# A change to a kernel

A Trainium2 kernel in raw Bass. Each change is traced through the code before it is run; then its result is given, and at the end why.

## The inputs

From the reference program:

~~~python
kernel_name = 'mk_hybrid_d2_jaxref_r8_0ae144'
~~~

The reference program's inputs, by name, type and shape:

~~~text
L0_attn_a_hidden_states: float32 [8, 256, 256]
L0_attn_a_Wq: float32 [2048, 256]
L0_attn_a_Wk: float32 [2048, 256]
L0_attn_a_Wv: float32 [2048, 256]
L0_attn_a_Wg: float32 [2048, 256]
L0_attn_a_Wo: float32 [256, 2048]
L0_attn_a_Ws1: float32 [16, 256]
L0_attn_a_Ws2: float32 [1024, 16]
L0_attn_a_bs2: float32 [1024]
L0_attn_a_g_norm_weight: float32 [128]
L0_attn_b_norm_w: float32 [256]
L0_attn_b_in_proj_w: float32 [3072, 256]
L0_attn_b_in_proj_b: float32 [3072]
L0_attn_b_conv_w: float32 [1536, 1, 4]
L0_attn_b_conv_b: float32 [1536]
L0_attn_b_x_proj_w: float32 [3096, 1536]
L0_attn_b_x_proj_b: float32 [3096]
L0_attn_b_A_log: float32 [24]
L0_attn_b_log2_alpha_base: float32 [24]
L0_attn_b_log2_beta: float32 [24]
L0_attn_b_surprise_ema: float32 [24]
L0_attn_b_out_proj_w: float32 [256, 1536]
L0_attn_b_out_proj_b: float32 [256]
L0_attn_b_res_gate: float32 [1]
L0_ffn_w_gate_up: float32 [2048, 256]
L0_ffn_w_proj: float32 [256, 1024]
L1_attn_a_qkv: float32 [256, 768]
L1_attn_a_o_proj: float32 [256, 256]
L1_attn_a_gamma: float32 [256]
L1_attn_a_beta: float32 [256]
L1_attn_b_w_q: float32 [256, 2048]
L1_attn_b_w_kv: float32 [256, 1024]
L1_attn_b_w_dense: float32 [2048, 256]
L1_ffn_gate_w: float32 [64, 256]
L1_ffn_w1: float32 [64, 176, 256]
L1_ffn_w2: float32 [64, 256, 176]
L1_ffn_w3: float32 [64, 176, 256]
L1_ffn_sw1: float32 [352, 256]
L1_ffn_sw2: float32 [256, 352]
L1_ffn_sw3: float32 [352, 256]
~~~

## The kernel

This version passes the check below. Parts that the changes do not touch are left out, as marked.

~~~python
from contextlib import ExitStack
import concourse.bass as bass
from concourse import mybir
F32 = mybir.dt.float32
BF16 = mybir.dt.bfloat16
F32R = mybir.dt.float32r
U32 = mybir.dt.uint32
I32 = mybir.dt.int32
ALU = mybir.AluOpType
ACT = mybir.ActivationFunctionType
AX = mybir.AxisListType
P = 128
BATCH, SEQ, D = 8, 256, 256
TILES = BATCH * SEQ // P
KD = D // P
TPB = SEQ // P
EPS_LN = 1e-5
EPS_F32 = 1.1920929e-07
def ds(i, n):
# ... lines 20 to 26 stand in the diff
        return self.n
    def wait(self, n):
        self.engine.wait_ge(self.sem, self.base + n)
# ... lines 30 to 49 stand in the diff
    def __init__(self, nc, layer):
        self.nc, self.layer, self.stack, self.sems = nc, layer, ExitStack(), []
    def __enter__(self):
        return self
    def __exit__(self, *e):
        if self.sems:
            self.nc.clear_and_free_semaphores(self.sems)
# ... lines 57 to 69 left out
class Shared:
    def __init__(self, s):
        self.x = s.sb("x", [P, TILES, D])
        self.xT = s.sb("xT", [P, KD, TILES * P])
# ... lines 74 to 76 left out
        self.minus_half = s.sb("minus_half", [P, TILES])
        self.ssm_norm_w, self.gamma, self.beta = (s.sb(n, [P, KD]) for n in ("ssm_norm_w", "gamma", "beta"))
def setup_block(nc, g, a, x_in, load=None):
    with Scope(nc, "setup") as s:
        loaded, made, own = s.sem("x_loaded"), s.sem("constants_made"), s.sem("pool_steps")
        with nc.Block() as block:
            @block.sync
            def _(sp):
                for h in range(4):
                    t = slice(h * TILES // 4, (h + 1) * TILES // 4)
# ... lines 87 to 94 left out
            def _(pool):
# ... lines 96 to 99 left out
                nc.gpsimd.affine_select(out=g.ident[:], in_=g.ident[:], compare_op=ALU.not_equal, fill=1.0,
                                        base=0, pattern=[[-1, P]], channel_multiplier=1).then_inc(made, 1)
                nc.gpsimd.affine_select(out=g.upper[:], in_=g.ones[:], compare_op=ALU.is_ge, fill=0.0,
                                        base=0, pattern=[[1, P]], channel_multiplier=-1).then_inc(made, 1)
                pool.wait_ge(made, 2)
def norm_block(nc, g, layer, second=None, scale=None, bias=None, residual=False, keep=None, load=None, make=None):
    with Scope(nc, f"{layer}_norm") as s:
        stats = s.sb("stats", [P, TILES, 6])
        work = s.sb("work", [P, 8, TILES])
# ... lines 109 to 123 left out
        pool_works = residual or keep is not None
        with nc.Block() as block:
            @block.sync
            def _(sp):
                if load:
                    load(sp)
# ... lines 130 to 140 stand in the diff
                st.done(nc.vector.tensor_tensor(tmp2, stats[:, :, 2], stats[:, :, 5], ALU.add))
                st.mark(nc.vector.tensor_scalar(mean, mean, 0.5, None, ALU.mult))
                st.done(nc.vector.tensor_tensor(tmp, tmp, tmp, ALU.mult))
                st.done(nc.vector.scalar_tensor_tensor(out=tmp, in0=tmp, scalar=D / 4.0, in1=tmp2,
                                                       op0=ALU.mult, op1=ALU.add))
# ... lines 146 to 152 stand in the diff
                        if pool_works:
                            dve.wait_ge(added[i], r)
                        first = nc.vector.tensor_scalar(xn[i][:], g.x[:, ds(t, 1), :].rearrange("p a c -> p (a c)"),
                                                        mean[:, ds(t, 1)], rstd[:, ds(t, 1)],
                                                        ALU.subtract, ALU.mult)
                        if second is None:
                            first.then_inc(xn_ready[i], 1)
                        else:
                            first.then_inc(xn_half[i], 1)
# ... lines 162 to 167 stand in the diff
                    make(pool)
                pool.wait_ge(var_ready, 1)
                nc.gpsimd.tensor_tensor(rstd, ve, g.minus_half[:], ALU.pow).then_inc(rstd_ready, 1)
                if second is not None:
                    st = Steps(pool, pool_steps)
                    pool.wait_ge(rstd_ready, 1)
                    st.done(nc.gpsimd.tensor_tensor(ratio, rstd, rstd, ALU.mult))
                    st.done(nc.gpsimd.tensor_tensor(ratio, ratio, tmp, ALU.mult))
# ... lines 176 to 182 stand in the diff
                            if residual:
                                xt = g.x[:, ds(t, 1), :].rearrange("p a c -> p (a c)")
                                nc.gpsimd.tensor_tensor(xt, xt, xn[i][:], ALU.add).then_inc(added[i], 1)
# ... lines 186 to 201 stand in the diff
                    act.wait_ge(turned[i], r + 1)
                    if scale is None:
                        nc.scalar.activation(g.xT[:, :, ds((r * 2 + i) * P, P)], ps[i][:], ACT.Copy).then_inc(stored[i], KD)
                        return
                    for k in range(KD):
                        out = g.xT[:, k, ds((r * 2 + i) * P, P)]
# ... lines 208 to 211 left out
                with act.Fori(1, TILES // 2) as r:
                    for i in range(2):
                        keep(r, i)
                for i in range(2):
                    act.wait_ge(stored[i], KD * TILES // 2)
def wait(engine, sem, value):
    if not (isinstance(value, int) and value <= 0):
        engine.wait_ge(sem, value)
# ... lines 220 to 228 left out
def attn_a_layer(nc, g, a):
    with Scope(nc, "attn_a") as s:
# ... lines 231 to 234 left out
        s1 = s.sb("s1", [17, TILES * P])
# ... lines 236 to 293 left out
def attn_a_block(nc, g, a, s, w, wo, ws2, s1, cos, sin, mask, smask):
# ... lines 295 to 331 left out
        sems(n) for n in ("qvT_out", "qvT_kept", "w2_out", "w2_masked", "o_out", "oss_ready", "rstd_ready", "og_ready", "ogT_out", "ogT_kept"))
    oss_scaled = sems("oss_scaled")
    eps_o, eps_set = s.sb("eps_o", [P, TPB]), s.sem("eps_set")
    y_out, y_added, x_copied, x_half = (s.sem(n) for n in ("y_out", "y_added", "x_copied", "x_half"))
    dve_steps, act_steps = s.sem("dve_steps"), s.sem("act_steps")
    rounds = BATCH * PAIRS
# ... lines 338 to 350 stand in the diff
        step(rounds, 0, True, False, False)
    def head(n, u):
        return (n // BATCH) * 2 + u
    assert PAIR_W == BATCH * DA
    with nc.Block() as block:
        @block.sync
        def _(sp):
            def round_(n, p, tail, back, front):
                m, q = n + 1, 1 - p
                if front:
                    wait(sp, w_low, m - 1)
                    sp.dma_start(stage[q][:], a["w_qkvg"][:, ds(((m // BATCH + 1) % PAIRS) * PAIR_W + (m % BATCH) * DA, DA)]
                                 .rearrange("(k p) n -> p k n", p=P)).then_inc(w_staged[q], 16)
            run(sp, round_)
        @block.tensor
        def _(pe):
            mm, tr = nc.tensor.matmul, nc.tensor.transpose
            def round_(n, p, tail, back, front):
# ... lines 369 to 422 left out
                def turn_qv(u):
# ... lines 424 to 426 left out
                    elif tail:
# ... lines 428 to 651 left out
        def _(pool):
# ... lines 653 to 666 left out
            def round_(n, p, tail, back, front):
                m, q = n + 1, 1 - p
                def add_halves(u, t):
                    pool.wait_ge(roped[t][u], m + 1)
                    nc.gpsimd.tensor_tensor(m1[t][u][:], m1[t][u][:], m2[t][u][:], ALU.add).then_inc(added[t][u], 1)
                def rstd(u):
                    pool.wait_ge(oss_ready[u], n + 1)
                    nc.gpsimd.tensor_tensor(oss[u][:], oss[u][:], eps_o[:], ALU.add).then_inc(oss_scaled[u], 1)
                    pool.wait_ge(oss_scaled[u], n + 1)
                    nc.gpsimd.tensor_tensor(orstd[u][:], oss[u][:], g.minus_half[:, 0:TPB], ALU.pow).then_inc(rstd_ready[u], 1)
                if front and not (isinstance(n, int) and n + 2 >= rounds):
                    for u in two:
                        wait(pool, proj_out[1][u], m)
                    copy_x(n + 2, p)
                if front:
                    for t in range(TPB):
                        wait(pool, proj_out[t][1], m)
                    split_w(m, q)
                if front:
                    add_halves(0, 0)
                    add_halves(0, 1)
                    add_halves(1, 0)
                if back:
                    rstd(0)
                    rstd(1)
                if front:
                    add_halves(1, 1)
# ... lines 694 to 698 left out
GROUP = 64
def ternary_block(nc, g, layer, w_in, groups, rows, wT):
    width = w_in.shape[1]
    W = rows * width
    per = W // GROUP
    KW = width // P
    two = range(2)
    with Scope(nc, layer) as s:
        w32, wb, pos, sign, hat = ([s.sb(f"{n}{i}", [P, W], dt) for i in two] for n, dt in (
            ("w32_", F32), ("wb", BF16), ("magnitude", F32), ("sign", F32), ("hat", F32)))
        mag, scl32, thr = ([s.sb(f"{n}{i}", [P, per]) for i in two] for n in ("mag", "scl32_", "thr"))
        scl = [s.sb(f"scl{i}", [P, per], BF16) for i in two]
# ... lines 711 to 718 left out
        def spread(t):
            return t[:].unsqueeze(2).to_broadcast([P, per, GROUP])
# ... lines 721 to 791 left out
def ternary_ffn_block(nc, g, layer, guT, wpT, reloaded=None):
# ... lines 793 to 795 left out
    rounds = TOKENS // NT
    two = range(2)
    with Scope(nc, layer) as s:
# ... lines 799 to 812 left out
        with nc.Block() as block:
# ... lines 814 to 856 left out
                def round_(n, p, back, front):
                    m, q = n + 1, 1 - p
                    if not front:
                        return
                    for j in range(CH + 1):
                        if j < CH:
                            act.wait_ge(gateup_ready, m * CH + j + 1)
                            wait(act, h_ready, m * CH + j - 1)
                            nc.scalar.activation(th[j % 2][:], gate[j % 2][:], ACT.Tanh, scale=0.5).then_inc(tanh_ready, 1)
                        if j >= 1:
                            act.wait_ge(h_ready, m * CH + j)
                            if j == 1:
                                wait(act, y_ready, (m - 1) * NU)
                            nc.scalar.activation(hh[q][:, j - 1, :], h[(j - 1) % 2][:], ACT.Copy).then_inc(high_ready, 1)
                            wait(act, summed, m * (CH - 1) + (max(j - 3, 1) if j >= 3 else 0))
                            nc.scalar.activation(sq[(j - 1) % 2][:], h[(j - 1) % 2][:], ACT.Square).then_inc(squared, 1)
# ... lines 873 to 875 left out
                def round_(n, p, back, front):
                    m, q = n + 1, 1 - p
                    for j in range(CH):
                        if front and j:
                            pool.wait_ge(squared, m * CH + j + 1)
                            if j == 1:
                                wait(pool, ss_ready, m - 1)
                            else:
                                pool.wait_ge(summed, m * (CH - 1) + j - 1)
                            nc.gpsimd.tensor_tensor(acc[q][:], sq[0][:] if j == 1 else acc[q][:], sq[j % 2][:], ALU.add).then_inc(summed, 1)
                        if back and j == 3:
                            pool.wait_ge(ss_copied, n + 1)
                            for i in two:
                                wait(pool, y_added[i], n * 2)
                            nc.gpsimd.tensor_tensor(inv[:], ssum[:], g.minus_half[:, 0:NU], ALU.pow).then_inc(inv_ready, 1)
                pipelined(pool, rounds, round_)
            @block.vector
            def _(dve):
# ... lines 894 to 927 left out
                for i in two:
                    dve.wait_ge(y_added[i], TILES // 2)
# ... lines 930 to 949 left out
def conv_block(nc, g, a, s, xm, half):
# ... lines 951 to 968 left out
    carriers = [(s.sb(f"carrier{i}", [P, 1]), s.sem(f"carried{i}")) for i in two]
    dve_steps = s.sem("dve_steps")
    rounds = CM // 2
    with nc.Block() as block:
        @block.sync
        def _(sp):
# ... lines 975 to 987 stand in the diff
                        pe.wait_ge(ps_kept[i][t], r)
                        at = half * HT + t * NT
                        for k in range(KD):
# ... lines 991 to 1001 stand in the diff
                    for t in two:
                        act.wait_ge(ps_out[i][0] if t == 0 else mm_done[i], r + 1)
                        nc.scalar.activation(xp[i][:, 2 * t:2 * t + 2, PAD:], ps[i][t][:].rearrange("p (b n) -> p b n", b=2),
                                             ACT.Identity, bias=bias_now[i][:]).then_inc(ps_kept[i][t], 1)
                for i in two:
# ... lines 1007 to 1012 stand in the diff
                nc.gpsimd.memset(xp[i][:, :, 0:PAD], 0.0).then_inc(padded, 1)
            pool.wait_ge(small, 48)
            def copy_bias(r, i):
                wait(pool, conv_done[i], r)
                nc.gpsimd.tensor_copy(bias_now[i][:], bias[:, ds(r * 2 + i, 1)]).then_inc(bias_copied[i], 1)
            def split(r, i):
                high, low = (part[:, ds(r * 2 + i, 1), :].rearrange("p a c -> p (a c)") for part in xm)
                x = xg[i][:].rearrange("p b n -> p (b n)")
                pool.wait_ge(gated[i], r + 1)
                nc.gpsimd.tensor_copy(high, x).then_inc(high_done[i], 1)
                pool.wait_ge(high_done[i], r + 1)
                carry(nc, g, carriers[i], r)
# ... lines 1025 to 1035 stand in the diff
                pool.wait_ge(low_done[i], rounds)
        @block.vector
        def _(dve):
            st = Steps(dve, dve_steps)
            V = nc.vector
            dve.wait_ge(small, 48)
            st.mark(V.tensor_scalar(cw[:], cw[:], 0.5, None, ALU.mult))
# ... lines 1043 to 1052 left out
                                                 in1=acc[i][:], op0=ALU.mult, op1=ALU.add)
                    if j < PAD:
                        st.done(ins)
                    else:
                        ins.then_inc(conv_done[i], 1)
            def gate(r, i):
                dve.wait_ge(th_done[i], r + 1)
# ... lines 1060 to 1072 stand in the diff
    M2 = 2 * HM
    NT = 512
    w = s.sb("w", [P, CM, M2])
    b = s.sb("b", [M2, 1])
    hv = s.sb("head_values", [P, 4, HM])
    dmT = s.sb("dmT", [M2, HT])
# ... lines 1079 to 1161 left out
def scan_block(nc, g, a, s, xm, surprise, ab, half):
# ... lines 1163 to 1208 left out
    rounds = CM * HB
    def run(engine, step, per_round=None, steps=None):
        for n in range(-1, HB - 1):
            step(n, n % 2, n >= 1, n >= 0, True, n == HB - 2)
        with engine.Fori(1, CM) as c:
            if steps:
                steps.enter(c - 1, HB * per_round)
# ... lines 1216 to 1223 left out
    with nc.Block() as block:
        @block.sync
        def _(sp):
# ... lines 1227 to 1245 left out
            with sp.Fori(2, CM + 1) as c:
# ... lines 1247 to 1251 left out
        def _(pool):
# ... lines 1253 to 1262 left out
            def split_low(pair, k):
                pool.wait_ge(w_high[k], pair + 1)
                G.tensor_tensor(group(ws[1], k), group(wx, k), group(ws[0], k), ALU.subtract).then_inc(w_low[k], 1)
            def round_(n, p, tail, back, front, split):
# ... lines 1267 to 1287 left out
                if front and not (isinstance(n, int) and n + 2 >= rounds):
# ... lines 1289 to 1298 left out
        def _(pe):
            mm, tr = nc.tensor.matmul, nc.tensor.transpose
            pe.wait_ge(loaded, 5 * 16)
            def round_(n, p, tail, back, front, split):
                m, q = n + 1, 1 - p
                def project_bc(k):
# ... lines 1305 to 1314 left out
                    elif k % GS == GS - 1:
# ... lines 1316 to 1406 left out
        def _(act):
# ... lines 1408 to 1410 left out
            def split_high(pair, k, used, count):
                act.wait_ge(wx_loaded[k], (pair + 1) * 16)
# ... lines 1413 to 1416 left out
            def round_(n, p, tail, back, front, split):
                m, q = n + 1, 1 - p
                if tail:
                    act.wait_ge(yzT_out, n)
                    F(yzT[:], pY[:, 0:SEQ], ACT.Copy).then_inc(yzT_kept, 1)
                if back:
                    act.wait_ge(g_ready, n + 1)
                    F(q2[:], q1[:], ACT.Tanh).then_inc(gt_ready, 1)
                if split:
                    split_high(m // HB + 1, 0, wx_used[0], m + 1)
                if front:
                    act.wait_ge(z_kept, m + 1)
                    F(zth[:], zt[:], ACT.Tanh, scale=0.5).then_inc(z_tanh, 1)
                if split:
                    split_high(m // HB + 1, 1, wx_used[1], m + 1)
                if front:
                    act.wait_ge(bc_out, m + 1)
                    act.wait_ge(bias_copied, m + 1)
                    bias = [bias_now[q][:, h:h + 1] for h in range(2)]
                    st.mark(F(BC[q][:, 0, :], pBC[q][:, 0, :], ACT.Identity, bias=bias[0]))
                    F(BC[q][:, 1, :], pBC[q][:, 1, :], ACT.Identity, bias=bias[1]).then_inc(bc_kept, 1)
                    st.mark(F(sq[q][:, 0, :], pBC[q][:, 0, :], ACT.Square, bias=bias[0]))
                    F(sq[q][:, 1, :], pBC[q][:, 1, :], ACT.Square, bias=bias[1]).then_inc(bc_squared, 1)
                    act.wait_ge(xt_out, m + 1)
                    F(xt[q][:], pG[:], ACT.Copy).then_inc(xt_kept, 1)
                if split:
                    split_high(m // HB + 1, 2, bc_out, m + 1)
# ... lines 1444 to 1509 left out
def small_attn_layer(nc, g, a):
    with Scope(nc, "small") as s:
# ... lines 1512 to 1518 left out
        def make(pool):
            nc.gpsimd.memset(neg[:], 0.0).then_inc(made, 1)
            pool.wait_ge(made, 1)
            nc.gpsimd.affine_select(out=neg[:], in_=neg[:], compare_op=ALU.is_ge, fill=-1e30,
                                    base=0, pattern=[[-1, P]], channel_multiplier=1).then_inc(made, 1)
        norm_block(nc, g, "small", second=EPS_LN, scale=g.gamma, bias=g.beta, residual=True, load=load, make=make)
        small_attn_block(nc, g, s, wqkv, wo, neg, loaded, made)
def small_attn_block(nc, g, s, wqkv, wo, neg, loaded, made):
    two = range(2)
    def per(name, shape):
        return [s.sb(f"{name}{u}", shape) for u in two]
    xc = per("xc", [P, KD, SEQ])
    qkT = per("qkT", [P, 4, SEQ])
    v = per("v", [P, TPB, D])
    sm = per("sm", [P, 3, P])
    pr = per("pr", [P, 3, P])
    pT = per("pT", [P, 3, P])
    cT = per("cT", [P, KD, SEQ])
    nmax, esum, rs = (per(n, [P, TPB]) for n in ("nmax", "esum", "rs"))
# ... lines 1538 to 1542 left out
        return [s.sem(f"{name}{u}") for u in two]
    (x_copied, q_out, q_kept, k_out, k_kept, v_out, v_kept, s_out, s_masked, max_ready, exp_ready,
     pr_ready, pT_out, pT_kept, c_out, c_kept, y_out, y_added) = (sems(n) for n in (
         "x_copied", "q_out", "q_kept", "k_out", "k_kept", "v_out", "v_kept", "s_out", "s_masked", "max_ready",
         "exp_ready", "pr_ready", "pT_out", "pT_kept", "c_out", "c_kept", "y_out", "y_added"))
    dve_steps, act_steps = s.sem("dve_steps"), s.sem("act_steps")
    rounds = BATCH // 2
# ... lines 1550 to 1564 stand in the diff
                        for e in range(2):
                            for k in range(KD):
                                c = (2 * half + e) * P
                                last = mm(QK[u][:, e, :], wqkv[:, k, c:c + P], g.xT[:, k, ds((r * 2 + u) * SEQ, SEQ)],
                                          start=(k == 0), stop=(k == KD - 1))
                        last.then_inc(out[u], 1)
# ... lines 1571 to 1598 left out
                        last = mm(C[u][:, e, P:SEQ], v[u][:, 1, c], pT[u][:, 2, :], start=False, stop=True)
                    last.then_inc(c_out[u], 1)
                for u in two:
                    pe.wait_ge(c_kept[u], r + 1)
                    for t in range(TPB):
                        for e in range(2):
# ... lines 1605 to 1615 stand in the diff
                    F(qkT[u][:, 0:2, :], QK[u][:], ACT.Copy, scale=D ** -0.5).then_inc(q_kept[u], 1)
                    act.wait_ge(k_out[u], r + 1)
                    F(qkT[u][:, 2:4, :], QK[u][:], ACT.Copy).then_inc(k_kept[u], 1)
                    act.wait_ge(v_out[u], r + 1)
                    act.wait_ge(c_out[u], r)
                    F(v[u][:], V_[u][:], ACT.Copy).then_inc(v_kept[u], 1)
# ... lines 1622 to 1624 left out
                    F(pr[u][:, 1:3, :], sm[u][:, 1:3, :], ACT.Exp, bias=nmax[u][:, 1:2],
                      accum_out=esum[u][:, 1:2]).then_inc(exp_ready[u], 1)
                for u in two:
                    act.wait_ge(pT_out[u], r + 1)
                    F(pT[u][:], M[u][:], ACT.Copy).then_inc(pT_kept[u], 1)
                for u in two:
# ... lines 1631 to 1642 stand in the diff
                    st.mark(V.tensor_tensor(sm[u][:, 0, :], M[u][:, 0, :], neg[:], ALU.add))
                    st.mark(V.tensor_scalar(sm[u][:, 1, :], M[u][:, 1, :], 0.0, None, ALU.add))
                    st.done(V.tensor_tensor(sm[u][:, 2, :], M[u][:, 2, :], neg[:], ALU.add))
                    st.mark(V.tensor_reduce(nmax[u][:, 0:1], sm[u][:, 0, :], AX.X, ALU.max, negate=True))
                    V.tensor_reduce(nmax[u][:, 1:2], sm[u][:, 1:3, :], AX.XY, ALU.max, negate=True).then_inc(max_ready[u], 1)
                for u in two:
                    dve.wait_ge(exp_ready[u], r + 1)
                    st.done(V.reciprocal(rs[u][:], esum[u][:]))
                    st.mark(V.tensor_scalar(pr[u][:, 0, :], pr[u][:, 0, :], rs[u][:, 0:1], None, ALU.mult))
                    V.tensor_scalar(pr[u][:, 1:3, :], pr[u][:, 1:3, :], rs[u][:, 1:2], None, ALU.mult).then_inc(pr_ready[u], 1)
                for u in two:
                    dve.wait_ge(y_out[u], r + 1)
# ... lines 1655 to 1660 stand in the diff
HS = 2 * HE
TOKENS = BATCH * SEQ
SKIP = 65536.0
SUMS = 2
def moe_layer(nc, g, a, layer, dram):
    xn_rows, buf, x_rows = dram
    with Scope(nc, layer) as s:
# ... lines 1668 to 1670 left out
        with Scope(nc, f"{layer}_first") as f:
            xn = f.sb("xn", [P, TILES, D])
# ... lines 1673 to 1693 left out
def route_block(nc, g, a, layer, xn, xn_rows, x_rows, buf, weights):
    U = TILES // 2
    HU = U // 2
    two = range(2)
    with Scope(nc, layer) as s:
# ... lines 1699 to 1714 left out
        before = s.sb("before", [P, U + 1, NE])
# ... lines 1716 to 1727 left out
        with nc.Block() as block:
            @block.sync
            def _(sp):
# ... lines 1731 to 1735 left out
                for rows in x_rows[1:]:
                    sp.dma_start(rows.rearrange("(t p) d -> p t d", p=P), zrow[:].unsqueeze(1).to_broadcast([P, TILES + 1, D])).then_inc(stored, 16)
# ... lines 1738 to 1745 left out
            def _(pool):
# ... lines 1747 to 1753 left out
                G.affine_select(out=strict[:], in_=g.ones[:], compare_op=ALU.is_gt, fill=0.0, base=0,
                                pattern=[[1, P]], channel_multiplier=-1).then_inc(tables, 1)
                G.iota(iota_e[:], pattern=[[0, U], [1, NE]], base=0, channel_multiplier=0,
                       allow_small_or_imprecise_dtypes=True).then_inc(tables, 1)
                G.iota(tok[:], pattern=[[P, U]], base=0, channel_multiplier=1,
                       allow_small_or_imprecise_dtypes=True).then_inc(tables, 1)
                G.iota(empty[:, :, 0:1], pattern=[[1, CAP], [1, 1]], base=TOKENS, channel_multiplier=0,
# ... lines 1761 to 1769 left out
                pool.wait_ge(scattered, 16 * TILES * TOPK)
            @block.tensor
            def _(pe):
# ... lines 1773 to 1775 left out
                for r in two:
# ... lines 1777 to 1782 left out
                        pe.wait_ge(logits_kept, n + 1)
                        wait(pe, lt_kept, n)
                        for u in range(HU):
                            last = nc.tensor.transpose(Lt[:, u, :], lT[:, u * P:(u + 1) * P], g.ident[:])
                        last.then_inc(lt_out, 1)
                    pe.wait_ge(mask_ready, r + 1)
# ... lines 1789 to 1797 stand in the diff
                for r in two:
                    for h in two:
                        n = r * 2 + h
                        act.wait_ge(logits_out, n + 1)
                        wait(act, lt_out, n)
                        nc.scalar.activation(lT[0:NE, :], L[:], ACT.Copy).then_inc(logits_kept, 1)
                        act.wait_ge(lt_out, n + 1)
                        wait(act, exp_asked, r)
# ... lines 1806 to 1813 stand in the diff
                V = nc.vector
                dve.wait_ge(tables, 4)
                for r in two:
                    dve.wait_ge(lt_kept, 2 * r + 2)
                    st.done(V.tensor_reduce(nm[:], lg[:], AX.X, ALU.max))
                    V.tensor_tensor(e[:], lg[:], nm[:].unsqueeze(2).to_broadcast([P, U, NE]), ALU.subtract).then_inc(exp_asked, 1)
# ... lines 1820 to 1864 left out
                    st.mark(V.scalar_tensor_tensor(out=gsl[:], in0=topf[:, :, 0:TOPK], scalar=float(CAP), in1=pm[:],
                                                   op0=ALU.mult, op1=ALU.add))
                    st.wait(st.n)
                    st.done(V.scalar_tensor_tensor(out=ssl[:], in0=keepf[:], scalar=-SKIP, in1=gsl[:],
                                                   op0=ALU.mult, op1=ALU.add))
                    st.done(V.tensor_scalar(ssl[:], ssl[:], SKIP, None, ALU.add))
# ... lines 1871 to 1879 stand in the diff
        rows = s.sb("rows", [NE, CAP, 2])
        ps = s.ps("ps", [P, 2, NE])
        loaded, turned, kept = s.sem("loaded"), s.sem("turned"), s.sem("kept")
        with nc.Block() as block:
            @block.sync
            def _(sp):
# ... lines 1886 to 1898 left out
def shared_expert(nc, g, a, layer, s):
# ... lines 1900 to 1916 left out
    def gate_up(pe, c):
        pe.wait_ge(loaded, 64)
        for j, (at, size) in enumerate(parts):
            i = j % 2
            pe.wait_ge(h_ready, c * CH + (j - 1 if j >= 2 else 0))
            for bank, first in ((gate[i], at), (up[i], HS + at)):
                for k in range(KD):
                    last = nc.tensor.matmul(bank[0:size, :], w13[:, k, first:first + size], g.xT[:, k, ds(c * NT, NT)],
# ... lines 1925 to 1957 left out
def experts_block(nc, g, a, layer, xn_rows, idx, gate, x_rows, weights):
    U = EU
    rounds = NE // U
    two, four = range(2), range(U)
    HB = HE - P
    with Scope(nc, layer) as s:
# ... lines 1964 to 1979 left out
        W = [s.ps(f"W{u}", [P, 2, P]) for u in two]
        Yp = [s.ps(f"Y{u}", [P, D]) for u in two]
        def per(name, n=U):
            return [s.sem(f"{name}{u}") for u in range(n)]
        gathered = [per(f"gathered{p}_") for p in two]
        x_out, x_kept, h_out, th_ready, hh_ready, w_out, w_kept, y_out, y_kept, stored = (
            per(n) for n in ("x_out", "x_kept", "h_out", "th_ready", "hh_ready",
                             "w_out", "w_kept", "y_out", "y_kept", "stored"))
        dve_steps, act_steps = s.sem("dve_steps"), s.sem("act_steps")
# ... lines 1989 to 2001 stand in the diff
            return count * (U // 2) + u // 2
        with nc.Block() as block:
            @block.sync
            def _(sp):
                def round_(n, p, back, front):
                    if not back:
                        sp.dma_start(x_rows[0][0:TOKENS, :].rearrange("(t p) d -> p t d", p=P), g.x[:]).then_inc(x_moved, 16)
                    elif not isinstance(n, int):
                        for u in four:
                            sp.wait_ge(h_out[u], n + 1)
                            weights.load13(n + 2, p, u)
                            sp.wait_ge(y_out[u], n + 1)
                            weights.load2(n + 2, p, u)
                run(sp, round_)
                for u in four:
                    sp.wait_ge(stored[u], 16 * rounds)
            @block.gpsimd
            def _(pool):
# ... lines 2020 to 2039 left out
                        nc.gpsimd.indirect_dma_start(
                            out=x_rows[u % SUMS], out_offset=bass.IndirectOffsetOnAxis(ap=to[:, u:u + 1], axis=0),
                            in_=out[u][:], in_offset=None, compute_op=ALU.add).then_inc(stored[u], 16)
                def round_(n, p, back, front):
                    if not back:
                        gather(0, 0)
                        gather(1, 1)
                        pool.wait_ge(x_moved, 16)
                        return
                    if not isinstance(n, int):
                        gather(n + 2, p)
                    add(n)
                run(pool, round_)
            @block.tensor
            def _(pe):
                mm, tr = nc.tensor.matmul, nc.tensor.transpose
                def round_(n, p, back, front):
                    m, q = n + 1, 1 - p
                    for u in four:
                        b = u % 2
# ... lines 2060 to 2100 left out
                def round_(n, p, back, front):
                    m, q = n + 1, 1 - p
                    for u in four:
                        b = u % 2
                        if front:
                            act.wait_ge(x_out[u], m + 1)
                            if u >= 2:
                                act.wait_ge(h_out[u - 2], m + 1)
                            else:
                                wait(act, h_out[u + 2], m)
                            F(xeT[b][:], X[b][:], ACT.Copy).then_inc(x_kept[u], 1)
                        if back:
                            act.wait_ge(w_out[u], n + 1)
                            if u >= 2:
                                act.wait_ge(y_out[u - 2], n + 1)
                            else:
                                wait(act, y_out[u + 2], n)
                            st.mark(F(hTa[b][:], W[b][:, 0, :], ACT.Copy))
                            F(hTb[b][:], W[b][0:HB, 1, :], ACT.Copy).then_inc(w_kept[u], 1)
                        if front:
                            act.wait_ge(h_out[u], m + 1)
                            if u >= 2:
                                act.wait_ge(hh_ready[u - 2], m + 1)
                            else:
                                wait(act, hh_ready[u + 2], m)
                            F(th[b][:], H[b][:, 0:HE], ACT.Tanh, scale=0.5).then_inc(th_ready[u], 1)
# ... lines 2127 to 2131 left out
                def round_(n, p, back, front):
                    m, q = n + 1, 1 - p
                    for u in four:
                        b = u % 2
                        if back:
                            dve.wait_ge(y_out[u], n + 1)
                            wait(dve, stored[u], n * 16)
                            V.tensor_scalar(out[u][:], Yp[b][:], gate[:, ds(n * U + u, 1)], None, ALU.mult).then_inc(y_kept[u], 1)
                        if front:
                            dve.wait_ge(th_ready[u], m + 1)
                            st.done(V.scalar_tensor_tensor(out=sg[b][:], in0=th[b][:], scalar=1.0, in1=H[b][:, 0:HE],
                                                           op0=ALU.add, op1=ALU.mult))
                            wait(dve, w_out[u], m - 1)
                            V.tensor_tensor(hh[q][u][:], sg[b][:], H[b][:, HE:2 * HE], ALU.mult).then_inc(hh_ready[u], 1)
                run(dve, round_, U, st)
def sum_block(nc, g, layer, x_rows):
    QT = TILES // 4
    with Scope(nc, layer) as s:
        part = [s.sb(f"part{i}", [P, TILES, D]) for i in range(SUMS - 1)]
# ... lines 2151 to 2169 left out
def gqa_layer(nc, g, a):
    with Scope(nc, "gqa") as s:
# ... lines 2172 to 2185 left out
        def make(pool):
            nc.gpsimd.memset(neg[:], 0.0).then_inc(made, 1)
            pool.wait_ge(made, 1)
            nc.gpsimd.affine_select(out=neg[:], in_=neg[:], compare_op=ALU.is_ge, fill=-1e30,
                                    base=0, pattern=[[-1, P]], channel_multiplier=1).then_inc(made, 1)
# ... lines 2191 to 2193 left out
def gqa_block(nc, g, s, wq, wkv, wd, neg, idb, loaded, made):
# ... lines 2195 to 2216 left out
    s_out, max_ready, exp_ready, pn_ready, pT_out, pT_kept, c_out, c_kept = (per_head(n) for n in (
        "s_out", "max_ready", "exp_ready", "pn_ready", "pT_out", "pT_kept", "c_out", "c_kept"))
    q_out, q_kept, qT_out, qT_kept = ([s.sem(f"{n}{t}") for t in range(TPB)] for n in ("q_out", "q_kept", "qT_out", "qT_kept"))
    kv_out, kv_kept, kT_out, kT_kept, y_out, y_added, x_copied = (s.sem(n) for n in (
        "kv_out", "kv_kept", "kT_out", "kT_kept", "y_out", "y_added", "x_copied"))
    dve_steps, act_steps = s.sem("dve_steps"), s.sem("act_steps")
# ... lines 2223 to 2235 stand in the diff
        @block.tensor
        def _(pe):
            mm, tr = nc.tensor.matmul, nc.tensor.transpose
            pe.wait_ge(loaded, 7 * 16)
            pe.wait_ge(made, 3)
            pe.wait_ge(w_low, 2 * KD)
# ... lines 2242 to 2394 left out
        def _(dve):
# ... lines 2396 to 2401 left out
            def round_(n, p, back, front):
                if not back:
                    return
                def row_max(h):
                    dve.wait_ge(s_out[h], n + 1)
                    st.mark(V.tensor_reduce(nmax[h][:, 0:1], M[h][:, 0, :], AX.X, ALU.max, negate=True))
                    V.tensor_reduce(nmax[h][:, 1:2], M[h][:, 1:3, :], AX.XY, ALU.max, negate=True).then_inc(max_ready[h], 1)
                def normalise(h):
                    dve.wait_ge(exp_ready[h], n + 1)
                    st.done(V.reciprocal(rs[h][:], esum[h][:]))
                    st.mark(V.tensor_scalar(pn[h][:, 0, :], pr[h][:, 0, :], rs[h][:, 0:1], None, ALU.mult))
                    V.tensor_scalar(pn[h][:, 1:3, :], pr[h][:, 1:3, :], rs[h][:, 1:2], None, ALU.mult).then_inc(pn_ready[h], 1)
                def keep_pT(h):
                    dve.wait_ge(pT_out[h], n + 1)
                    V.tensor_copy(pT[h][:], M[h][:]).then_inc(pT_kept[h], 1)
                for h in heads:
                    row_max(h)
                for pair in ((0, 1), (2, 3)):
                    for h in pair:
                        normalise(h)
                    for h in pair:
                        keep_pT(h)
                dve.wait_ge(y_out, n + 1)
                xt = g.x[:, ds((n // NG) * TPB, TPB), :]
                V.tensor_tensor(xt, xt, Y[:], ALU.add).then_inc(y_added, 1)
# ... lines 2427 to 2429 left out
        def _(pool):
# ... lines 2431 to 2436 left out
            def round_(n, p, back, front):
                m = n + 1
                if front and not (isinstance(n, int) and n + 2 >= rounds):
                    wait(pool, q_out[1], m)
                    wait(pool, kv_out, m)
                    copy_x(n + 2, p)
# ... lines 2443 to 2559 left out
~~~

## The check

Each version is built for the chip and then run in the instruction-level simulator with its race detector on. The run must end, and the outputs must be finite and agree with the reference within bounds. A version can fail by a data race, a semaphore race, a deadlock, NaN or inf, wrong values, a read of memory that it has not written, or a refusal by the build. The simulator fills memory that was never written with NaN and refuses most reads of bytes that still belong to an earlier tile.

## Change 1, to the kernel above

~~~diff
--- before.py
+++ after.py
@@ -20,7 +20,7 @@
     return bass.ds(i, n)
 class Steps:
     def __init__(self, engine, sem):
-        self.engine, self.sem, self.base, self.n = engine, sem, 0, 0
+        self.engine, self.sem, self.base, self.n, self.first = engine, sem, 0, 0, 0
     def mark(self, instruction):
         instruction.then_inc(self.sem, 1)
         self.n += 1
@@ -30,20 +30,30 @@
     def done(self, instruction):
         self.wait(self.mark(instruction))
     def enter(self, i, per_round):
-        self.saved, self.per = self.base + self.n, per_round
-        self.base, self.n = i * per_round + self.saved, 0
+        self.base, self.n, self.per = self.base + self.n, 0, per_round
+        self.peeled = isinstance(i, int)
+        if not self.peeled:
+            self.saved = self.base - self.first * per_round
+            self.base = i * per_round + self.saved
     def leave(self, rounds):
         assert self.n == self.per, (self.n, self.per)
-        self.base, self.n = self.saved + rounds * self.per, 0
+        if self.peeled:
+            self.first = 1 if rounds > 1 else 0
+        else:
+            self.base, self.n, self.first = self.saved + rounds * self.per, 0, 0
 def pipelined(engine, rounds, step, per_round=None, steps=None):
     step(-1, 1, False, True)
-    with engine.Fori(0, (rounds - 2) // 2) as i:
+    def pair(i):
         if steps:
             steps.enter(i, 2 * per_round)
         for p in range(2):
             step(i * 2 + p, p, True, True)
         if steps:
             steps.leave((rounds - 2) // 2)
+    pair(0)
+    if (rounds - 2) // 2 > 1:
+        with engine.Fori(1, (rounds - 2) // 2) as i:
+            pair(i)
     step(rounds - 2, 0, True, True)
     step(rounds - 1, 1, True, False)
 class Scope:
@@ -130,11 +140,14 @@
             @block.vector
             def _(dve):
                 st = Steps(dve, dve_steps)
-                with dve.Fori(0, TILES) as t:
+                def round_(t):
                     st.enter(t, 1)
                     st.mark(nc.vector.bn_stats(stats[:, ds(t, 1), :].rearrange("p a c -> p (a c)"),
                                                g.x[:, ds(t, 1), :].rearrange("p a c -> p (a c)")))
                     st.leave(TILES)
+                round_(0)
+                with dve.Fori(1, TILES) as t:
+                    round_(t)
                 st.wait(0)
                 st.mark(nc.vector.tensor_tensor(mean, stats[:, :, 1], stats[:, :, 4], ALU.add))
                 st.mark(nc.vector.tensor_tensor(tmp, stats[:, :, 1], stats[:, :, 4], ALU.subtract))
@@ -146,7 +159,7 @@
                 st.done(nc.vector.tensor_scalar(ve, tmp, 1.0 / D, EPS_LN, ALU.mult, ALU.add))
                 nc.vector.tensor_scalar(tmp, tmp, 1.0 / D, None, ALU.mult).then_inc(var_ready, 1)
                 dve.wait_ge(rstd_ready, 2 if second is not None else 1)
-                with dve.Fori(0, TILES // 2) as r:
+                def round_(r):
                     for i in range(2):
                         t = r * 2 + i
                         dve.wait_ge(turned[i], r)
@@ -162,6 +175,9 @@
                             dve.wait_ge(xn_half[i], r + 1)
                             nc.vector.tensor_scalar(xr[i][:], xn[i][:], rstd2[:, ds(t, 1)], None,
                                                     ALU.mult).then_inc(xn_ready[i], 1)
+                round_(0)
+                with dve.Fori(1, TILES // 2) as r:
+                    round_(r)
             @block.gpsimd
             def _(pool):
                 if make:
@@ -176,7 +192,7 @@
                     st.done(nc.gpsimd.tensor_scalar(ratio, ratio, second, None, ALU.add))
                     nc.gpsimd.tensor_tensor(rstd2, ratio, g.minus_half[:], ALU.pow).then_inc(rstd_ready, 1)
                 if pool_works:
-                    with pool.Fori(0, TILES // 2) as r:
+                    def round_(r):
                         for i in range(2):
                             t = r * 2 + i
                             pool.wait_ge(xn_ready[i], r + 1)
@@ -186,16 +202,22 @@
                             else:
                                 nc.gpsimd.tensor_copy(keep[:, ds(t, 1), :].rearrange("p a c -> p (a c)"),
                                                       xn[i][:]).then_inc(added[i], 1)
+                    round_(0)
+                    with pool.Fori(1, TILES // 2) as r:
+                        round_(r)
                     for i in range(2):
                         pool.wait_ge(added[i], TILES // 2)
             @block.tensor
             def _(pe):
-                with pe.Fori(0, TILES // 2) as r:
+                def round_(r):
                     for i in range(2):
                         pe.wait_ge(xn_ready[i], r + 1)
                         pe.wait_ge(stored[i], r * KD)
                         nc.tensor.transpose(ps[i][:, 0, :], src[i][:, 0:P], g.ident[:])
                         nc.tensor.transpose(ps[i][:, 1, :], src[i][:, P:D], g.ident[:]).then_inc(turned[i], 1)
+                round_(0)
+                with pe.Fori(1, TILES // 2) as r:
+                    round_(r)
             @block.scalar
             def _(act):
                 def keep(r, i):
@@ -338,13 +360,17 @@
     def run(engine, step, per_round=None, steps=None):
         step(-1, 1, False, False, True)
         step(0, 0, False, True, True)
-        with engine.Fori(0, (rounds - 4) // 2) as i:
+        def pair(i):
             if steps:
                 steps.enter(i, 2 * per_round)
             for n in (1, 2):
                 step(i * 2 + n, n % 2, True, True, True)
             if steps:
                 steps.leave((rounds - 4) // 2)
+        pair(0)
+        if (rounds - 4) // 2 > 1:
+            with engine.Fori(1, (rounds - 4) // 2) as i:
+                pair(i)
         step(rounds - 3, 1, True, True, True)
         step(rounds - 2, 0, True, True, True)
         step(rounds - 1, 1, True, True, False)
@@ -975,13 +1001,16 @@
             sp.dma_start(bias[:], a["in_bxT"]).then_inc(small, 16)
             sp.dma_start(cw[:], a["conv_wT"].rearrange("(c p) n -> p c n", p=P)).then_inc(small, 16)
             sp.dma_start(cb[:], a["conv_bT"]).then_inc(small, 16)
-            with sp.Fori(0, rounds) as r:
+            def round_(r):
                 for i in two:
                     sp.wait_ge(mm_done[i], r)
                     sp.dma_start(w[i][:], a["in_wx"][ds(r * 2 + i, 1), :, :, :].rearrange("a p k n -> p (a k) n")).then_inc(w_loaded[i], 16)
+            round_(0)
+            with sp.Fori(1, rounds) as r:
+                round_(r)
         @block.tensor
         def _(pe):
-            with pe.Fori(0, rounds) as r:
+            def round_(r):
                 for i in two:
                     pe.wait_ge(w_loaded[i], (r + 1) * 16)
                     for t in two:
@@ -991,11 +1020,14 @@
                             last = nc.tensor.matmul(ps[i][t][:], w[i][:, k, :], g.xT[:, k, at:at + NT],
                                                     start=(k == 0), stop=(k == KD - 1))
                         last.then_inc(ps_out[i][0] if t == 0 else mm_done[i], 1)
+            round_(0)
+            with pe.Fori(1, rounds) as r:
+                round_(r)
         @block.scalar
         def _(act):
             act.wait_ge(small, 48)
             act.wait_ge(padded, 2)
-            with act.Fori(0, rounds) as r:
+            def round_(r):
                 for i in two:
                     act.wait_ge(conv_done[i], r)
                     act.wait_ge(bias_copied[i], r + 1)
@@ -1007,6 +1039,9 @@
                     act.wait_ge(conv_done[i], r + 1)
                     act.wait_ge(gated[i], r)
                     nc.scalar.activation(th[i][:], acc[i][:], ACT.Tanh).then_inc(th_done[i], 1)
+            round_(0)
+            with act.Fori(1, rounds) as r:
+                round_(r)
         @block.gpsimd
         def _(pool):
             for i in two:
@@ -1025,11 +1060,15 @@
                 nc.gpsimd.tensor_tensor(low, x, high, ALU.subtract).then_inc(low_done[i], 1)
             for i in two:
                 copy_bias(0, i)
-            with pool.Fori(0, rounds - 1) as r:
+            def round_(r):
                 for i in two:
                     copy_bias(r + 1, i)
                 for i in two:
                     split(r, i)
+            round_(0)
+            if rounds - 1 > 1:
+                with pool.Fori(1, rounds - 1) as r:
+                    round_(r)
             for i in two:
                 split(rounds - 1, i)
             for i in two:
@@ -1060,13 +1099,16 @@
                 dve.wait_ge(low_done[i], r)
                 V.scalar_tensor_tensor(out=xg[i][:], in0=th[i][:], scalar=1.0, in1=acc[i][:],
                                        op0=ALU.add, op1=ALU.mult).then_inc(gated[i], 1)
-            with dve.Fori(0, rounds) as r:
+            def round_(r):
                 st.enter(r, 2 * 3)
                 conv(r, 0)
                 conv(r, 1)
                 gate(r, 0)
                 gate(r, 1)
                 st.leave(rounds)
+            round_(0)
+            with dve.Fori(1, rounds) as r:
+                round_(r)
             for i in two:
                 dve.wait_ge(gated[i], rounds)
 def surprise_block(nc, g, a, s, xm, surprise, ab):
@@ -1550,15 +1592,18 @@
     with nc.Block() as block:
         @block.gpsimd
         def _(pool):
-            with pool.Fori(0, rounds) as r:
+            def round_(r):
                 for u in two:
                     pool.wait_ge(v_out[u], r)
                     nc.gpsimd.tensor_copy(xc[u][:], g.xT[:, :, ds((r * 2 + u) * SEQ, SEQ)]).then_inc(x_copied[u], 1)
+            round_(0)
+            with pool.Fori(1, rounds) as r:
+                round_(r)
         @block.tensor
         def _(pe):
             mm = nc.tensor.matmul
             pe.wait_ge(loaded, 32)
-            with pe.Fori(0, rounds) as r:
+            def round_(r):
                 for u in two:
                     for half, (out, kept) in enumerate(((q_out, q_kept), (k_out, k_kept))):
                         pe.wait_ge(k_kept[u] if half == 0 else q_kept[u], r + half)
@@ -1605,11 +1650,14 @@
                             last = mm(V_[u][:, t, :], cT[u][:, e, t * P:(t + 1) * P], wo[:, e, :],
                                       start=(e == 0), stop=(e == 1))
                     last.then_inc(y_out[u], 1)
+            round_(0)
+            with pe.Fori(1, rounds) as r:
+                round_(r)
         @block.scalar
         def _(act):
             st = Steps(act, act_steps)
             F = nc.scalar.activation
-            with act.Fori(0, rounds) as r:
+            def round_(r):
                 st.enter(r, 2)
                 for u in two:
                     act.wait_ge(q_out[u], r + 1)
@@ -1631,12 +1679,15 @@
                     act.wait_ge(c_out[u], r + 1)
                     F(cT[u][:], C[u][:], ACT.Copy).then_inc(c_kept[u], 1)
                 st.leave(rounds)
+            round_(0)
+            with act.Fori(1, rounds) as r:
+                round_(r)
         @block.vector
         def _(dve):
             st = Steps(dve, dve_steps)
             V = nc.vector
             dve.wait_ge(made, 2)
-            with dve.Fori(0, rounds) as r:
+            def round_(r):
                 st.enter(r, 2 * 4 + 2 * 2)
                 for u in two:
                     dve.wait_ge(s_out[u], r + 1)
@@ -1655,6 +1706,9 @@
                     xt = g.x[:, ds((r * 2 + u) * TPB, TPB), :]
                     V.tensor_tensor(xt, xt, V_[u][:], ALU.add).then_inc(y_added[u], 1)
                 st.leave(rounds)
+            round_(0)
+            with dve.Fori(1, rounds) as r:
+                round_(r)
             for u in two:
                 dve.wait_ge(y_added[u], rounds)
 NE, TOPK, CAP, HE = 64, 6, 128, 176
@@ -1789,9 +1843,12 @@
                     wait(pe, pos_read, r)
                     mm(Pp[:], g.ones[:], before[:, 0:U, :], start=True, stop=False)
                     mm(Pp[:], strict[:], mask[:], start=False, stop=True).then_inc(pos_out, 1)
-                with pe.Fori(0, TILES // 4) as c:
+                def round_(c):
                     shared.gate_up(pe, c)
                     shared.project(pe, c)
+                round_(0)
+                with pe.Fori(1, TILES // 4) as c:
+                    round_(c)
             @block.scalar
             def _(act):
                 act.wait_ge(tables, 4)
@@ -1806,8 +1863,11 @@
                         nc.scalar.activation(lg[:, h * HU:(h + 1) * HU, :], Lt[:, :, 0:NE], ACT.Copy).then_inc(lt_kept, 1)
                     act.wait_ge(exp_asked, r + 1)
                     nc.scalar.activation(e[:], e[:], ACT.Exp).then_inc(exp_ready, 1)
-                with act.Fori(0, TILES // 4) as c:
+                def round_(c):
                     shared.tanh(act, c)
+                round_(0)
+                with act.Fori(1, TILES // 4) as c:
+                    round_(c)
             @block.vector
             def _(dve):
                 st = Steps(dve, dve_steps)
@@ -1871,9 +1931,12 @@
                     st.done(V.tensor_copy(sslots[r][:], ssl[:]))
                     V.tensor_scalar(tok[:], tok[:], float(U * P), None, ALU.add).then_inc(slots_ready, 1)
                     dve.wait_ge(slots_ready, r + 1)
-                with dve.Fori(0, TILES // 4) as c:
+                def round_(c):
                     shared.hidden(dve, c)
                     shared.add(dve, c)
+                round_(0)
+                with dve.Fori(1, TILES // 4) as c:
+                    round_(c)
                 dve.wait_ge(shared.y_added, TILES)
 def slots_block(nc, g, layer, buf, idx, gate):
     with Scope(nc, layer) as s:
@@ -1989,13 +2052,17 @@
         x_moved, to_ready, cur_ready = (s.sem(n) for n in ("x_moved", "to_ready", "cur_ready"))
         def run(engine, step, per_round=None, steps=None):
             step(-1, 1, False, True)
-            with engine.Fori(0, (rounds - 2) // 2) as i:
+            def pair(i):
                 if steps:
                     steps.enter(i, 2 * per_round)
                 for p in two:
                     step(i * 2 + p, p, True, True)
                 if steps:
                     steps.leave((rounds - 2) // 2)
+            pair(0)
+            if (rounds - 2) // 2 > 1:
+                with engine.Fori(1, (rounds - 2) // 2) as i:
+                    pair(i)
             step(rounds - 2, 0, True, True)
             step(rounds - 1, 1, True, False)
         def before(count, u):
@@ -2223,13 +2290,17 @@
     rounds = BATCH * NG
     def run(engine, step, per_round=None, steps=None):
         step(-1, 1, False, True)
-        with engine.Fori(0, (rounds - 2) // 2) as i:
+        def pair(i):
             if steps:
                 steps.enter(i, 2 * per_round)
             for p in two:
                 step(i * 2 + p, p, True, True)
             if steps:
                 steps.leave((rounds - 2) // 2)
+        pair(0)
+        if (rounds - 2) // 2 > 1:
+            with engine.Fori(1, (rounds - 2) // 2) as i:
+                pair(i)
         step(rounds - 2, 0, True, True)
         step(rounds - 1, 1, True, False)
     with nc.Block() as block:
~~~

### Trace

1. The diff, hunk by hunk.
- `Steps`: new `first` and `peeled`; `enter` and `leave` rewritten. Touches the bases of every step semaphore whose rounds call `enter` and `leave`.
- `pipelined`: the pair with i = 0 is emitted statically, then `Fori(1, (rounds - 2) // 2)`.
- `norm_block`: DVE statistics loop, DVE normalise loop, Pool loop and PE loop peeled (`stats`, `xn`, `xr`, `turned`, `stored`, `added`).
- attn_a `run`: pair(0) peeled.
- `conv_block`: SP, PE, ACT, Pool and DVE loops peeled (`w`, `ps`, `xp`, `xg`).
- `small_attn_block`: Pool, PE, ACT and DVE loops peeled.
- `route_block`: PE, ACT and DVE shared-expert loops peeled.
- `experts_block` `run`: pair(0) peeled.
- gqa `run`: pair(0) peeled.
No buffer, bank, semaphore or shape is added.

2. Does `Steps` keep its counts? Take the norm statistics: base 0, `enter(0, 1)` gives base 0, n 0, peeled. One mark gives n = 1. `leave(16)` leaves base and n and sets `first` to 1. `enter(t, 1)` then gives base 0 + 1 = 1, `saved` = 1 - 1·1 = 0, base = t. At t = 1 the target before the mark is 1, in the middle at t = 8 it is 8, at t = 15 it is 15. `leave` sets base = 0 + 16, n = 0, first = 0. `st.wait(0)` waits for 16, and sixteen increments were made. This agrees.

3. Does it hold when something precedes the pair? With prior count c and per = 12, the peeled trip starts at base c and ends with n = 12. The loop's `enter` gives c + 12, `saved` = c, base = c + 12i; at i = 1 that is c + 12. Exit is c + 12·rounds. Where only one pair exists, `first` is 0 and base + n stays c + 12. The scan uses `steps.enter(c - 1, HB * per_round)` with a register c and `first` = 0, so `saved` is base + n as before. The counts hold.

4. Static zero waits appear now, such as `pe.wait_ge(stored[i], r * KD)` with r = 0 and `pe.wait_ge(ps_kept[i][t], r)`. Can the builder take a target of 0? The plain copy kernel in the language's documentation issues `gpsimd.wait_ge(dma_sem, i*32)` with a Python i = 0, so a zero target is ordinary. No target in these peeled bodies is negative. Closed.

5. Norm and conv order. Norm Pool r = 0 waits `xn_ready` ≥ 1, then r = 1 to 7 wait 2 to 8; `added[i]` ends at 8 = TILES // 2. Conv SP: r = 0 loads both `w`, r = 1 waits `mm_done` ≥ 1 before overwriting. Conv Pool: copy_bias(0), then peeled copy_bias(1) and split(0), the register loop from 1 to rounds - 2, then split(rounds - 1). The order and the values are those of one loop; the printed lines test no type of r.

6. Small attention: r = 0 then 1, 2, 3 with BATCH // 2 = 4. PE `r + half` gives 0, 1 for the first trip and 3, 4 for the last. The DVE per-round 12 equals 2·(3 + 1) + 2·(1 + 1): `mark`, `mark`, `done`, `mark`, then `done`, `mark`, which is 4 and 2 per u. Matches `2 * 4 + 2 * 2`.

7. Peeling turns n into a Python int for rounds that used to be registers. Which bodies test that? attn_a: `if front and not (isinstance(n, int) and n + 2 >= rounds): copy_x(n + 2, p)`. For the peeled n = 1, 2, n + 2 is 3, 4, below `rounds`, since the run needs at least six rounds, so the copy is made. The gqa guard has the same form, and n = 0, 1 give 2, 3. The scan guard is not affected because its run is unchanged. These close on the second half of the condition.

8. `experts_block` tests differently. SP: `if not back: ... elif not isinstance(n, int): ... weights.load13(n + 2, p, u) ... weights.load2(n + 2, p, u)`. Pool: `if not isinstance(n, int): gather(n + 2, p)` and then `add(n)`. There is no bound on n; the type alone stands for "inside the loop". `four = range(U)` and hh indices suggest U = 4, so rounds = 64 / 4 = 16.

9. Hand run of the old code: step(-1), register n = 0 to 13, then int 14, 15. Pool gathers 0 and 1 at the start, then 2 to 15 from the loop: 16 gathers, eight per parity. Int 14 and 15 rightly skip. Run of the new code: step(-1), int n = 0, 1, register n = 2 to 13, int 14, 15. Pool gathers 0, 1, then at n = 0 and 1 nothing, then 4 to 15. Gathers 2 and 3 are never issued. SP likewise never loads weights for rounds 2 and 3. Seven per parity remain.

10. Does something still satisfy the consumers? At step n = 1 the PE front is m = 2. It needs the second gather on `gathered[0][u]` and the second weight load of that parity; the PE wait lines are left out, but each parity's semaphore now holds one DMA's 16 there. SP at n = 2 first executes `sp.wait_ge(h_out[u], n + 1)`, for u = 0 a target of 3, before `load13(4, ...)`. `h_out[0]` reaches 3 only when PE has run m = 2's hidden matmul, which is behind the absent load. Pool at n = 2 would next gather round 4; its own wait lines are not shown, and if that gather came early the semaphore would be one short at the end anyway: seven increments of 16 against eight rounds.

11. The downstream waits confirm the cycle. ACT waits `x_out[u]` ≥ 3, DVE waits `th_ready[u]` ≥ 3, and SP ends with `stored[u]` ≥ 16 · 16 = 256; none can be reached when PE stops at m = 2. The Trainium skill's hang page describes this as an unsatisfiable set of semaphore waits. Had PE no such wait, it would reuse round 0's weights and rows, giving wrong values, but the printed `gathered` semaphores are per parity and u, meant for exactly that wait.

12. Remaining: route peels at c = 0 give `wait_ge(h_ready, 0)`; harmless in the printed lines.

13. Weighing: the `Steps` arithmetic and all plain peels hold. The certain fault is in `experts_block`, where the type test drops the loads and gathers of rounds 2 and 3 on every schedule. The forecast is a deadlock with PE waiting for DMAs never issued and SP waiting on `h_out`; wrong values rank second, only if an unseen wait were missing.

Verdict before the run: it deadlocks (chance of passing: 3 in 100).

### Result

The version deadlocked.

~~~text
DeadlockException: Deadlock detected!
simulate(): machine quiescent with 5 timeline(s) still parked — deadlock:
  Core 0: DVE waits for PE, PE waits for PL, PL waits for DVE.
  The program has branches, so an instruction said to be still to come may never run.
  Core 0: DVE is stuck at I-14864 (EventSemaphore, just before kernel.py:2206): moe1_exp_y_out0 (Sem154) is 1 and must be >= 2. PE I-14228 (Matmult, kernel.py:2162) would add 1, but comes 11 instructions after I-14212, where PE is stuck; 4 more instructions would add to it.
  Core 0: PE is stuck at I-14212 (EventSemaphore, just before kernel.py:2134): moe1_exp_gathered0_0 (Sem118) is 16 and must be >= 32. PL I-13903 (DMACopy, kernel.py:2094) would add 16, but comes 27 instructions after I-13848, where PL is stuck.
  Core 0: PL is stuck at I-13848 (EventSemaphore, just before kernel.py:246): moe1_exp_y_kept0 (Sem158) is 1 and must be >= 2. DVE I-14865 (TensorScalarPtr, kernel.py:2206) would add 1, but comes 1 instruction after I-14864, where DVE is stuck; 4 more instructions would add to it.
  Core 0: SP is stuck at I-19674 (FusedRegOps, just before kernel.py:1743): moe1_exp_h_out0 (Sem134) is 2 and must be >= 3. PE I-14223 (Matmult, kernel.py:2152) would add 1, but comes 8 instructions after I-14212, where PE is stuck; 3 more instructions would add to it.
  Core 0: ACT is stuck at I-14631 (EventSemaphore, just before kernel.py:2178): moe1_exp_x_out0 (Sem126) is 2 and must be >= 3. PE I-14214 (Matmult, kernel.py:2134) would add 1, but comes 2 instructions after I-14212, where PE is stuck; 3 more instructions would add to it.
~~~

## Trying a fix

Steps 8 to 10 found it: PE needs `gathered0_0` at 32 for round 2 but has 16, because integer n = 0 skips `gather`. DVE and Pool wait on round 1 behind PE. Both type tests, SP's and Pool's, must test `n + 2 >= rounds` too.

~~~diff
--- before.py
+++ after.py
@@ -2074,5 +2074,5 @@
                     if not back:
                         sp.dma_start(x_rows[0][0:TOKENS, :].rearrange("(t p) d -> p t d", p=P), g.x[:]).then_inc(x_moved, 16)
-                    elif not isinstance(n, int):
+                    elif not (isinstance(n, int) and n + 2 >= rounds):
                         for u in four:
                             sp.wait_ge(h_out[u], n + 1)
@@ -2114,5 +2114,5 @@
                         pool.wait_ge(x_moved, 16)
                         return
-                    if not isinstance(n, int):
+                    if not (isinstance(n, int) and n + 2 >= rounds):
                         gather(n + 2, p)
                     add(n)
~~~

Integers 0 and 1 now issue the loads and gathers for rounds 2 and 3, while 14 and 15 still skip. With the register trips this gives sixteen rounds, eight per parity, in the original order. The remaining risk is that the left-out bodies of `gather`, `load13` or `load2` treat an integer round specially, or that a later block hides another type test; the other printed guards already carry the bound. Chance of passing: 88 in 100.

The patched version passed the check.

The run confirms that both bounded tests end the deadlock and that the left-out bodies of `gather`, `load13` and `load2` take the integer rounds 2 and 3, which n = 0 and 1 pass to them; it was not made on a chip. The patch cures the fault and gives up no part of the peel. Neither hunk was run alone, so the SP line's necessity rests on the code. The printed guards elsewhere already bound `n`, so none of them needs mending.

## Why change 1 failed

The deciding rule comes from the code: `pair(0)` hands its round body Python ints. Before the change only rounds 14 and 15 reached these tests as ints with `back` set, so the type alone told the last rounds apart.

With Pool's line mended and SP's left, the weights of rounds 2 and 3 would still be missing (not run).

A chip would hang too: these are the program's own semaphore waits, and the Trainium skill's page on debugging hangs names unsatisfiable waits as a cause.

The trace in hindsight. Right outcome and cause. Steps 8 and 9 decided it; the counts of 16 gathers before and 14 after, seven per parity, follow from the code if U = 4.

Step 5, "the printed lines test no type of r", is false: `copy_bias` calls `wait(pool, conv_done[i], r)`, and `wait` tests `isinstance(value, int) and value <= 0`. It does no harm here, since the peeled trip passes 1 and the wait is still issued.

Step 11, "DVE waits `th_ready[u]` ≥ 3", names a wait of the code that DVE never reaches: the back part comes first, so it stops at `y_out[0]` ≥ 2. Step 12, "route peels at c = 0 give `wait_ge(h_ready, 0)`", holds only for j below 2; the target is j - 1 from j = 2 on.

U = 4 in step 8 was inferred. The PE wait in step 10 rested on left-out lines, and the message confirms it. The result also settles that Pool parks in `add(1)`, before n = 2, so its early gather is moot, and that step 13's wrong-values alternative did not occur.

To carry over. When loop trips are peeled into static calls, search every round body for tests such as `isinstance(n, int)` and check which trips now take the other branch. Where a test by type alone stands for the last rounds, peeled leading rounds take that branch too, while one that also bounds `n` against `rounds` tells them apart.
